# A change to a kernel

A Trainium2 kernel in Tile for eight cores. Each change is traced through the code before it is run; then its result is given, and at the end why.

## The inputs

From the reference program:

~~~python
kernel_name = 'mk_xattn_ffn_d1_seqx_r4_182020'
~~~

The reference program's inputs, by name, type and shape, before any split over the cores:

~~~text
x: bfloat16 [16, 256, 512]
ctx_2048: bfloat16 [16, 256, 512]
L0_xattn_ssm_kernel: bfloat16 [32, 512]
L0_xattn_D: bfloat16 [32]
L0_ffn_router_w: bfloat16 [512, 8]
L0_ffn_Wa: bfloat16 [8, 512, 128]
L0_ffn_Wb: bfloat16 [8, 128, 512]
~~~

## The kernel

This version passes the check below.

~~~python
from contextlib import ExitStack
import concourse.bass as bass
from concourse import mybir
from concourse.libnrt import (
    PhysicalAddress,
    get_dma_mask_from_physical,
    logical_to_physical_core_id,
)
from concourse.masks import make_identity
ALU = mybir.AluOpType
ACT = mybir.ActivationFunctionType
ENG = mybir.EngineType
BF, F16, F32 = mybir.dt.bfloat16, mybir.dt.float16, mybir.dt.float32
CORES = ("core_a", "core_b", "hbm")
H = 4
LT = 4
L = 512
NP = 576
NE = 8
SC = 1.0 / 32.0
def input_shard_spec():
    return {
        "x": (None, CORES, None),
        "ctx_2048": (None, CORES, None),
        "L0_xattn_ssm_kernel": (CORES, None),
        "L0_xattn_D": (CORES,),
    }
def pair_off(d):
    return sum(16 * (8 - k) for k in range(d))
def free_ap(t, offset, dims):
    a = t[:]
    return bass.AP(a.tensor, a.offset + offset, [a.ap[0], *[list(d) for d in dims]])
def kernel(tc, ins, outs):
    nc = tc.nc
    x_d, c_d = ins["x"], ins["ctx_2048"]
    ker_d, D_d = ins["L0_xattn_ssm_kernel"], ins["L0_xattn_D"]
    wr_d, wa_d, wb_d = ins["L0_ffn_router_w"], ins["L0_ffn_Wa"], ins["L0_ffn_Wb"]
    out_d = outs[0]
    with ExitStack() as es:
        cst = es.enter_context(tc.sbuf_pool(name="cst", bufs=1))
        wk = es.enter_context(tc.sbuf_pool(name="wk", bufs=2))
        pconv = es.enter_context(tc.psum_pool(name="pconv", bufs=2))
        ptr = es.enter_context(tc.psum_pool(name="ptr", bufs=2))
        pone = es.enter_context(tc.psum_pool(name="pone", bufs=1))
        pa = es.enter_context(tc.psum_pool(name="pa", bufs=2))
        every = cst.tile([128, 8, H, L], BF, name="every")
        cc = es.enter_context(
            tc.collective(replica_groups=[list(range(8))], shared_outs=[every[:]], sems=H)
        )
        nc.scalar.preload_act_table_set("natural_log_exp_and_others")
        kin = cst.tile([H, L], BF, name="kin")
        din = cst.tile([H, 1], BF, name="din")
        c_tok = [cst.tile([128, L], BF, name=f"c_tok{h}") for h in range(H)]
        x_tok = [cst.tile([128, L], BF, name=f"x_tok{h}") for h in range(H)]
        wr_b = cst.tile([128, LT, NE], BF, name="wr_b")
        wa = cst.tile([128, NE, LT, 128], BF, name="wa")
        wb = cst.tile([128, NE, L], BF, name="wb")
        strip = [cst.tile([128, L], F16, name=f"strip{h}") for h in range(H)]
        pad = cst.tile([H, 128 + L], F16, name="pad")
        def load_tok(eng, t, src, h):
            eng.dma_start(out=t[:], in_=src[:, h * 8 : h * 8 + 8, :].rearrange("b j l -> j b l"))
        nc.sync.dma_start(out=kin[:], in_=ker_d[:, :])
        nc.gpsimd.dma_start(out=din[:], in_=D_d[:].rearrange("(h o) -> h o", o=1))
        load_tok(nc.scalar, c_tok[0], c_d, 0)
        load_tok(nc.sync, x_tok[0], x_d, 0)
        load_tok(nc.gpsimd, c_tok[1], c_d, 1)
        eps_t = cst.tile([128, 1], F32, name="eps_t")
        nc.vector.memset(eps_t[:], 1e-5)
        c30 = cst.tile([128, 1], F32, name="c30")
        nc.vector.memset(c30[:], 15.0 * 0.6931471805599453)
        id_b = cst.tile([128, 128], BF, name="id_b")
        id_h = cst.tile([128, 128], F16, name="id_h")
        rev = cst.tile([128, 128], F16, name="rev")
        make_identity(nc, id_b[:])
        nc.vector.tensor_copy(id_h[:], id_b[:])
        nc.gpsimd.memset(rev[:], 0.0)
        nc.gpsimd.affine_select(
            out=rev[:], in_=rev[:], compare_op=ALU.not_equal, fill=1.0 / SC,
            base=-127, pattern=[[1, 128]], channel_multiplier=1,
        )
        nc.vector.memset(pad[:, L:], 0.0)
        nc.vector.tensor_copy(pad[:, 0:L], free_ap(kin, L - 1, [(-1, L)]))
        nc.vector.tensor_tensor(pad[:, L - 1 : L], kin[:, 0:1], din[:], ALU.add)
        for h in range(H):
            row = pad[h : h + 1, :]
            src = bass.AP(row.tensor, row.offset, [row.ap[0], [1, 128], [1, L]])
            (nc.sync if h % 2 == 0 else nc.scalar).dma_start(out=strip[h][:], in_=src)
        load_tok(nc.sync, x_tok[1], x_d, 1)
        load_tok(nc.sync, c_tok[2], c_d, 2)
        load_tok(nc.sync, x_tok[2], x_d, 2)
        load_tok(nc.sync, c_tok[3], c_d, 3)
        load_tok(nc.sync, x_tok[3], x_d, 3)
        nc.sync.dma_start(out=wr_b[:], in_=wr_d.rearrange("(p t) e -> p t e", t=LT))
        for g in range(2):
            nc.sync.dma_start(
                out=wa[:, g * 4 : g * 4 + 4],
                in_=wa_d[g * 4 : g * 4 + 4].rearrange("e (p t) r -> p e t r", t=LT),
            )
        for g in range(2):
            nc.sync.dma_start(
                out=wb[:, g * 4 : g * 4 + 4, :],
                in_=wb_d[g * 4 : g * 4 + 4].rearrange("e r o -> r e o"),
            )
        def rstd(out, var):
            ln = wk.tile([128, 1], F32, name="lnv")
            nc.scalar.activation(ln[:], var, ACT.Ln, bias=eps_t[:])
            nc.scalar.activation(out, ln[:], ACT.Exp, scale=-0.5)
        kvs, qTs, hTs, x2s, invs, ys = {}, {}, {}, {}, {}, {}
        def stage_a(h):
            cT = wk.tile([128, LT, 128], F16, name="cT")
            kv = wk.tile([128, LT, NP], F16, name="kv")
            pc = ptr.tile([128, LT, 128], BF, name="ptc", tag="ptr")
            for t in range(LT):
                nc.tensor.transpose(pc[:, t, :], c_tok[h][:, t * 128 : t * 128 + 128], id_b[:])
            nc.scalar.copy(cT[:], pc[:])
            nc.scalar.activation(kv[:, :, 0:128], pc[:], ACT.Square)
            for d in range(1, 8):
                n = 16 * (8 - d)
                o = pair_off(d)
                nc.vector.tensor_tensor(
                    kv[:, :, o : o + n], cT[:, :, 0:n], cT[:, :, 16 * d : 16 * d + n], ALU.mult
                )
            st = wk.tile([128, 6], F32, name="st1")
            mv = wk.tile([128, 2], F32, name="mv1")
            rs = wk.tile([128, 1], F32, name="rs1")
            nc.vector.bn_stats(st[:], x_tok[h][:])
            nc.vector.bn_aggr(mv[:], st[:])
            rstd(rs[:], mv[:, 1:2])
            q_tok = wk.tile([128, L], F16, name="q_tok")
            nc.vector.tensor_scalar(
                free_ap(q_tok, 127, [(128, LT), (-1, 128)]),
                x_tok[h][:].rearrange("p (t l) -> p t l", t=LT),
                mv[:, 0:1], rs[:], ALU.subtract, ALU.mult,
            )
            qT = wk.tile([128, LT, 128], F16, name="qT")
            pq = ptr.tile([128, LT, 128], F16, name="ptq", tag="ptr")
            for t in range(LT):
                nc.tensor.transpose(pq[:, t, :], q_tok[:, t * 128 : t * 128 + 128], id_h[:])
            nc.scalar.copy(qT[:], pq[:])
            kvs[h], qTs[h] = kv, qT
        def stage_b(h):
            kv, qT = kvs[h], qTs[h]
            P = wk.tile([128, LT, NP], F16, name="P")
            for lt in range(LT):
                for half in range(2):
                    c0 = half * 288
                    ps = pconv.tile([128, 288], F32, name="ps")
                    for s in range(lt + 1):
                        f0 = 384 - (lt - s) * 128
                        nc.tensor.matmul(
                            ps[:], lhsT=strip[h][:, f0 : f0 + 128], rhs=kv[:, s, c0 : c0 + 288],
                            start=s == 0, stop=s == lt,
                        )
                    nc.scalar.activation(P[:, lt, c0 : c0 + 288], ps[:], ACT.Copy, scale=SC)
            prod = wk.tile([128, LT, 8, 128], F16, name="prod")
            for d in range(8):
                n = 16 * (8 - d)
                o = pair_off(d)
                if d == 0:
                    nc.vector.tensor_tensor(prod[:, :, 0, :], P[:, :, 0:128], qT[:], ALU.mult)
                    continue
                a_out, b_out = d * 128 + 16 * d, (8 - d) * 128
                p2 = free_ap(P, o, [(NP, LT), (0, 2), (1, n)])
                if a_out < b_out:
                    o2 = free_ap(prod, a_out, [(1024, LT), (b_out - a_out, 2), (1, n)])
                    q2 = free_ap(qT, 0, [(128, LT), (16 * d, 2), (1, n)])
                else:
                    o2 = free_ap(prod, b_out, [(1024, LT), (a_out - b_out, 2), (1, n)])
                    q2 = free_ap(qT, 16 * d, [(128, LT), (-16 * d, 2), (1, n)])
                nc.vector.tensor_tensor(o2, p2, q2, ALU.mult)
            py = pone.tile([128, L], F32, name="py")
            nc.tensor.matmul(py[:], lhsT=id_b[:], rhs=x_tok[h][:], start=True, stop=False)
            for lt in range(LT):
                for k in range(8):
                    nc.tensor.matmul(
                        py[:, lt * 128 : lt * 128 + 128], lhsT=prod[:, lt, k, :], rhs=rev[:],
                        start=False, stop=(lt == LT - 1 and k == 7),
                    )
            st2 = wk.tile([128, 6], F32, name="st2")
            mv2 = wk.tile([128, 2], F32, name="mv2")
            rs2 = wk.tile([128, 1], F32, name="rs2")
            nc.vector.bn_stats(st2[:], py[:])
            nc.vector.bn_aggr(mv2[:], st2[:])
            rstd(rs2[:], mv2[:, 1:2])
            h_tok = wk.tile([128, L], F16, name="h_tok")
            nc.vector.tensor_scalar(
                h_tok[:], py[:], mv2[:, 0:1], rs2[:], ALU.subtract, ALU.mult
            )
            x2 = wk.tile([128, L], F32, name="x2", bufs=4)
            nc.scalar.copy(x2[:], py[:])
            nn = wk.tile([128, 1], F32, name="nn")
            n2 = wk.tile([128, 1], F32, name="n2")
            inv = wk.tile([128, 1], F32, name="inv", bufs=4)
            nc.vector.tensor_scalar(nn[:], mv2[:, 1:2], rs2[:], rs2[:], ALU.mult, ALU.mult)
            nc.vector.tensor_scalar(nn[:], nn[:], 512.0, 1e-24, ALU.mult, ALU.max)
            nc.scalar.activation(n2[:], nn[:], ACT.Ln, scale=float(2.0**30))
            nc.scalar.activation(inv[:], n2[:], ACT.Exp, scale=-0.5, bias=c30[:])
            hT = wk.tile([128, LT, 128], F16, name="hT", bufs=4)
            ph = ptr.tile([128, LT, 128], F16, name="pth", tag="ptr")
            for t in range(LT):
                nc.tensor.transpose(ph[:, t, :], h_tok[:, t::LT], id_h[:])
            nc.scalar.copy(hT[:], ph[:])
            hTs[h], x2s[h], invs[h] = hT, x2, inv
        def stage_c(h):
            hT, x2, inv = hTs[h], x2s[h], invs[h]
            pl = ptr.tile([128, NE], F32, name="pl", tag="ptr")
            for t in range(LT):
                nc.tensor.matmul(
                    pl[:], lhsT=hT[:, t, :], rhs=wr_b[:, t, :], start=t == 0, stop=t == LT - 1
                )
            v8 = wk.tile([128, 8], F32, name="v8")
            nm = wk.tile([128, 1], F32, name="nm")
            ex = wk.tile([128, NE], F32, name="ex")
            em = wk.tile([128, NE], F32, name="em")
            sm = wk.tile([128, 1], F32, name="sm")
            rr = wk.tile([128, 1], F32, name="rr")
            comb = wk.tile([128, NE], F16, name="comb")
            nc.vector.max(v8[:], pl[:])
            nc.vector.tensor_scalar(nm[:], v8[:, 0:1], inv[:], -1.0, ALU.mult, ALU.mult)
            nc.scalar.activation(ex[:], pl[:], ACT.Exp, scale=inv[:], bias=nm[:])
            nc.vector.scalar_tensor_tensor(
                em[:], pl[:], v8[:, 1:2], ex[:], ALU.is_ge, ALU.mult, accum_out=sm[:]
            )
            nc.vector.reciprocal(rr[:], sm[:])
            nc.vector.tensor_scalar(comb[:], em[:], rr[:], None, ALU.mult)
            aT = wk.tile([128, NE, 128], BF, name="aT")
            cB = wk.tile([128, NE, 128], F16, name="cB")
            for g in range(2):
                pat = pa.tile([128, 4, 128], F32, name="pat", tag="pa")
                for e in range(4):
                    for t in range(LT):
                        nc.tensor.matmul(
                            pat[:, e, :], lhsT=wa[:, g * 4 + e, t, :], rhs=hT[:, t, :],
                            start=t == 0, stop=t == LT - 1,
                        )
                pcb = pa.tile([128, 4, 128], F32, name="pcb", tag="pa")
                for e in range(4):
                    ee = g * 4 + e
                    nc.tensor.matmul(
                        pcb[:, e, :], lhsT=comb[:, ee : ee + 1].to_broadcast([128, 128]),
                        rhs=id_h[:], start=True, stop=True,
                    )
                nc.scalar.copy(cB[:, g * 4 : g * 4 + 4, :], pcb[:])
                nc.vector.tensor_tensor(
                    aT[:, g * 4 : g * 4 + 4, :], pat[:], cB[:, g * 4 : g * 4 + 4, :], ALU.mult
                )
            pf = pone.tile([128, L], F32, name="pf")
            for e in range(NE):
                nc.tensor.matmul(
                    pf[:], lhsT=aT[:, e, :], rhs=wb[:, e, :], start=e == 0, stop=e == NE - 1
                )
            y = wk.tile([128, L], BF, name="y", bufs=4)
            nc.vector.tensor_tensor(y[:], pf[:], x2[:], ALU.add)
            ys[h] = y
        o5 = out_d.rearrange("b (r h j) l -> r h j b l", r=8, h=H)
        def gather(h):
            for arm in tc.SwitchCoreId([ENG.Pool, ENG.SP], n=128):
                rank = arm.logical % 8
                base = arm.logical - rank
                phys = [logical_to_physical_core_id(base + r, arm.node_id_4) for r in range(8)]
                if rank:
                    pa0 = PhysicalAddress.from_phys(phys[0], node_id=arm.node_id_4)
                    cc.remote_dma(
                        every[:, rank, h, :], ys[h][:], remote_sem=cc.sems[h],
                        pid=pa0.pnc, routing_id=pa0.rid,
                        dma_engine_mask=get_dma_mask_from_physical(phys[rank], phys[0]),
                    )
                else:
                    inc = sum(
                        get_dma_mask_from_physical(phys[r], phys[0]).bit_count()
                        for r in range(1, 8)
                    )
                    if h == 0:
                        cc.wait_entry_barrier(synchronizes=[every[:]])
                    nc.sync.dma_start(out=o5[0, h], in_=ys[h][:])
                    cc.wait_inc(cc.sems[h], inc, acquire=[every[:, :, h, :]])
                    for r in range(1, 8):
                        nc.sync.dma_start(out=o5[r, h], in_=every[:, r, h, :])
        stage_a(0)
        stage_a(1)
        stage_b(0)
        stage_a(2)
        stage_b(1)
        stage_a(3)
        stage_b(2)
        stage_b(3)
        for h in range(H):
            stage_c(h)
            gather(h)
~~~

## The check

Each version is built for the chip and then run in the instruction-level simulator with its race detector on. The run must end, and the outputs must be finite and agree with the reference within bounds. A version can fail by a data race, a semaphore race, a deadlock, NaN or inf, wrong values, a read of memory that it has not written, or a refusal by the build. The simulator fills memory that was never written with NaN and refuses most reads of bytes that still belong to an earlier tile. Tile gives a tile its slot at its first write; tiles of one tag take their slots in the order in which the code first writes them, while other ready work may be reordered; a deadlock over slots is found when the kernel is built. The race detector takes semaphore waits and drains, with what follows from them, as order. Queue order serves between TensorE's matmuls and transposes, except in the row-tile case below; on another engine it does not order a compute instruction's write after an earlier compute instruction's read, whatever the distance. It also counts as data races, when nothing orders them, two engines on one PSUM bank and 32-partition quadrant, reads included; two matmuls from different row tiles of one tiling mode into one bank and quadrant; and two Pool instructions in which different Q7 cores both read or both write the same 16 partitions, the cores being counted from each operand's start partition. A wait on an engine's compute instruction covers its earlier compute instructions. Most reads of SBUF or PSUM bytes last written under another tensor's name are refused, padding included.

## Change 1, to the kernel above

~~~diff
--- before.py
+++ after.py
@@ -25,8 +25,10 @@
         "L0_xattn_ssm_kernel": (CORES, None),
         "L0_xattn_D": (CORES,),
     }
-def pair_off(d):
-    return sum(16 * (8 - k) for k in range(d))
+GROUPS = ((0, 1, 7), (2, 6, 3, 5, 4))
+GW = [sum(16 * (8 - d) for d in g) for g in GROUPS]
+def pair_off(g, d):
+    return sum(16 * (8 - k) for k in GROUPS[g][: GROUPS[g].index(d)])
 def free_ap(t, offset, dims):
     a = t[:]
     return bass.AP(a.tensor, a.offset + offset, [a.ap[0], *[list(d) for d in dims]])
@@ -38,7 +40,7 @@
     out_d = outs[0]
     with ExitStack() as es:
         cst = es.enter_context(tc.sbuf_pool(name="cst", bufs=1))
-        wk = es.enter_context(tc.sbuf_pool(name="wk", bufs=2))
+        wk = es.enter_context(tc.sbuf_pool(name="wk", bufs=4))
         pconv = es.enter_context(tc.psum_pool(name="pconv", bufs=2))
         ptr = es.enter_context(tc.psum_pool(name="ptr", bufs=2))
         pone = es.enter_context(tc.psum_pool(name="pone", bufs=1))
@@ -47,32 +49,30 @@
         cc = es.enter_context(
             tc.collective(replica_groups=[list(range(8))], shared_outs=[every[:]], sems=H)
         )
-        nc.scalar.preload_act_table_set("natural_log_exp_and_others")
         kin = cst.tile([H, L], BF, name="kin")
         din = cst.tile([H, 1], BF, name="din")
         c_tok = [cst.tile([128, L], BF, name=f"c_tok{h}") for h in range(H)]
         x_tok = [cst.tile([128, L], BF, name=f"x_tok{h}") for h in range(H)]
         wr_b = cst.tile([128, LT, NE], BF, name="wr_b")
-        wa = cst.tile([128, NE, LT, 128], BF, name="wa")
-        wb = cst.tile([128, NE, L], BF, name="wb")
+        wa = [cst.tile([128, 4, LT, 128], BF, name=f"wa{g}") for g in range(2)]
+        wb = [cst.tile([128, 4, L], BF, name=f"wb{g}") for g in range(2)]
         strip = [cst.tile([128, L], F16, name=f"strip{h}") for h in range(H)]
         pad = cst.tile([H, 128 + L], F16, name="pad")
-        def load_tok(eng, t, src, h):
-            eng.dma_start(out=t[:], in_=src[:, h * 8 : h * 8 + 8, :].rearrange("b j l -> j b l"))
-        nc.sync.dma_start(out=kin[:], in_=ker_d[:, :])
-        nc.gpsimd.dma_start(out=din[:], in_=D_d[:].rearrange("(h o) -> h o", o=1))
-        load_tok(nc.scalar, c_tok[0], c_d, 0)
-        load_tok(nc.sync, x_tok[0], x_d, 0)
-        load_tok(nc.gpsimd, c_tok[1], c_d, 1)
-        eps_t = cst.tile([128, 1], F32, name="eps_t")
-        nc.vector.memset(eps_t[:], 1e-5)
-        c30 = cst.tile([128, 1], F32, name="c30")
-        nc.vector.memset(c30[:], 15.0 * 0.6931471805599453)
+        def load_tok(t, src, h):
+            nc.sync.dma_start(
+                out=t[:], in_=src[:, h * 8 : h * 8 + 8, :].rearrange("b j l -> j b l")
+            )
+        nc.scalar.dma_start(out=kin[:], in_=ker_d[:, :])
+        load_tok(c_tok[0], c_d, 0)
+        nc.scalar.dma_start(out=din[:], in_=D_d[:].rearrange("(h o) -> h o", o=1))
+        load_tok(c_tok[1], c_d, 1)
+        load_tok(x_tok[0], x_d, 0)
+        nc.scalar.preload_act_table_set("natural_log_exp_and_others")
         id_b = cst.tile([128, 128], BF, name="id_b")
         id_h = cst.tile([128, 128], F16, name="id_h")
         rev = cst.tile([128, 128], F16, name="rev")
         make_identity(nc, id_b[:])
-        nc.vector.tensor_copy(id_h[:], id_b[:])
+        make_identity(nc, id_h[:])
         nc.gpsimd.memset(rev[:], 0.0)
         nc.gpsimd.affine_select(
             out=rev[:], in_=rev[:], compare_op=ALU.not_equal, fill=1.0 / SC,
@@ -81,128 +81,150 @@
         nc.vector.memset(pad[:, L:], 0.0)
         nc.vector.tensor_copy(pad[:, 0:L], free_ap(kin, L - 1, [(-1, L)]))
         nc.vector.tensor_tensor(pad[:, L - 1 : L], kin[:, 0:1], din[:], ALU.add)
-        for h in range(H):
+        def load_strip(h):
             row = pad[h : h + 1, :]
             src = bass.AP(row.tensor, row.offset, [row.ap[0], [1, 128], [1, L]])
-            (nc.sync if h % 2 == 0 else nc.scalar).dma_start(out=strip[h][:], in_=src)
-        load_tok(nc.sync, x_tok[1], x_d, 1)
-        load_tok(nc.sync, c_tok[2], c_d, 2)
-        load_tok(nc.sync, x_tok[2], x_d, 2)
-        load_tok(nc.sync, c_tok[3], c_d, 3)
-        load_tok(nc.sync, x_tok[3], x_d, 3)
+            nc.sync.dma_start(out=strip[h][:], in_=src)
+        load_strip(0)
+        load_strip(1)
+        load_tok(c_tok[2], c_d, 2)
+        load_tok(x_tok[1], x_d, 1)
+        load_tok(c_tok[3], c_d, 3)
+        load_tok(x_tok[2], x_d, 2)
+        load_strip(2)
+        load_tok(x_tok[3], x_d, 3)
+        load_strip(3)
         nc.sync.dma_start(out=wr_b[:], in_=wr_d.rearrange("(p t) e -> p t e", t=LT))
         for g in range(2):
             nc.sync.dma_start(
-                out=wa[:, g * 4 : g * 4 + 4],
-                in_=wa_d[g * 4 : g * 4 + 4].rearrange("e (p t) r -> p e t r", t=LT),
+                out=wa[g][:], in_=wa_d[g * 4 : g * 4 + 4].rearrange("e (p t) r -> p e t r", t=LT)
             )
         for g in range(2):
             nc.sync.dma_start(
-                out=wb[:, g * 4 : g * 4 + 4, :],
-                in_=wb_d[g * 4 : g * 4 + 4].rearrange("e r o -> r e o"),
-            )
-        def rstd(out, var):
-            ln = wk.tile([128, 1], F32, name="lnv")
-            nc.scalar.activation(ln[:], var, ACT.Ln, bias=eps_t[:])
-            nc.scalar.activation(out, ln[:], ACT.Exp, scale=-0.5)
-        kvs, qTs, hTs, x2s, invs, ys = {}, {}, {}, {}, {}, {}
-        def stage_a(h):
+                out=wb[g][:], in_=wb_d[g * 4 : g * 4 + 4].rearrange("e r o -> r e o")
+            )
+        cTs, kvs, qs, qTs, Ps, prods, pys = {}, {}, {}, {}, {}, {}, {}
+        hs, hTs, x2s, invs, combs, rrs, pats, aTs, ys = {}, {}, {}, {}, {}, {}, {}, {}, {}
+        def CT(h):
             cT = wk.tile([128, LT, 128], F16, name="cT")
-            kv = wk.tile([128, LT, NP], F16, name="kv")
+            kv = [wk.tile([128, LT, GW[g]], F16, name=f"kv{g}") for g in range(2)]
             pc = ptr.tile([128, LT, 128], BF, name="ptc", tag="ptr")
             for t in range(LT):
                 nc.tensor.transpose(pc[:, t, :], c_tok[h][:, t * 128 : t * 128 + 128], id_b[:])
             nc.scalar.copy(cT[:], pc[:])
-            nc.scalar.activation(kv[:, :, 0:128], pc[:], ACT.Square)
-            for d in range(1, 8):
-                n = 16 * (8 - d)
-                o = pair_off(d)
-                nc.vector.tensor_tensor(
-                    kv[:, :, o : o + n], cT[:, :, 0:n], cT[:, :, 16 * d : 16 * d + n], ALU.mult
-                )
+            nc.scalar.activation(kv[0][:, :, 0:128], pc[:], ACT.Square)
+            cTs[h], kvs[h] = cT, kv
+        def KV(h, eng):
+            cT = cTs[h]
+            for g in range(2):
+                for d in GROUPS[g]:
+                    if d == 0:
+                        continue
+                    n, o = 16 * (8 - d), pair_off(g, d)
+                    eng.tensor_tensor(
+                        kvs[h][g][:, :, o : o + n], cT[:, :, 0:n], cT[:, :, 16 * d : 16 * d + n],
+                        ALU.mult,
+                    )
+        def LN(h):
             st = wk.tile([128, 6], F32, name="st1")
             mv = wk.tile([128, 2], F32, name="mv1")
             rs = wk.tile([128, 1], F32, name="rs1")
             nc.vector.bn_stats(st[:], x_tok[h][:])
             nc.vector.bn_aggr(mv[:], st[:])
-            rstd(rs[:], mv[:, 1:2])
+            nc.vector.tensor_scalar(rs[:], mv[:, 1:2], 1e-5, -0.5, ALU.add, ALU.pow)
             q_tok = wk.tile([128, L], F16, name="q_tok")
             nc.vector.tensor_scalar(
                 free_ap(q_tok, 127, [(128, LT), (-1, 128)]),
                 x_tok[h][:].rearrange("p (t l) -> p t l", t=LT),
                 mv[:, 0:1], rs[:], ALU.subtract, ALU.mult,
             )
+            qs[h] = q_tok
+        def QT(h):
             qT = wk.tile([128, LT, 128], F16, name="qT")
             pq = ptr.tile([128, LT, 128], F16, name="ptq", tag="ptr")
             for t in range(LT):
-                nc.tensor.transpose(pq[:, t, :], q_tok[:, t * 128 : t * 128 + 128], id_h[:])
+                nc.tensor.transpose(pq[:, t, :], qs[h][:, t * 128 : t * 128 + 128], id_h[:])
             nc.scalar.copy(qT[:], pq[:])
-            kvs[h], qTs[h] = kv, qT
-        def stage_b(h):
-            kv, qT = kvs[h], qTs[h]
-            P = wk.tile([128, LT, NP], F16, name="P")
-            for lt in range(LT):
-                for half in range(2):
-                    c0 = half * 288
-                    ps = pconv.tile([128, 288], F32, name="ps")
+            qTs[h] = qT
+        def V(h):
+            P = [wk.tile([128, LT, GW[g]], F16, name=f"P{g}") for g in range(2)]
+            for g in range(2):
+                for lt in range(LT):
+                    ps = pconv.tile([128, 320], F32, name="ps")
                     for s in range(lt + 1):
                         f0 = 384 - (lt - s) * 128
                         nc.tensor.matmul(
-                            ps[:], lhsT=strip[h][:, f0 : f0 + 128], rhs=kv[:, s, c0 : c0 + 288],
-                            start=s == 0, stop=s == lt,
+                            ps[:, 0 : GW[g]], lhsT=strip[h][:, f0 : f0 + 128],
+                            rhs=kvs[h][g][:, s, :], start=s == 0, stop=s == lt,
                         )
-                    nc.scalar.activation(P[:, lt, c0 : c0 + 288], ps[:], ACT.Copy, scale=SC)
-            prod = wk.tile([128, LT, 8, 128], F16, name="prod")
-            for d in range(8):
-                n = 16 * (8 - d)
-                o = pair_off(d)
-                if d == 0:
-                    nc.vector.tensor_tensor(prod[:, :, 0, :], P[:, :, 0:128], qT[:], ALU.mult)
-                    continue
-                a_out, b_out = d * 128 + 16 * d, (8 - d) * 128
-                p2 = free_ap(P, o, [(NP, LT), (0, 2), (1, n)])
-                if a_out < b_out:
-                    o2 = free_ap(prod, a_out, [(1024, LT), (b_out - a_out, 2), (1, n)])
-                    q2 = free_ap(qT, 0, [(128, LT), (16 * d, 2), (1, n)])
-                else:
-                    o2 = free_ap(prod, b_out, [(1024, LT), (a_out - b_out, 2), (1, n)])
-                    q2 = free_ap(qT, 16 * d, [(128, LT), (-16 * d, 2), (1, n)])
-                nc.vector.tensor_tensor(o2, p2, q2, ALU.mult)
+                    nc.scalar.activation(P[g][:, lt, :], ps[:, 0 : GW[g]], ACT.Copy, scale=SC)
+            Ps[h] = P
+        def PR(h):
+            qT = qTs[h]
+            prods[h] = [
+                wk.tile([128, LT, len(GROUPS[g]), 128], F16, name=f"prod{g}") for g in range(2)
+            ]
+            for g in range(2):
+                P, prod, w = Ps[h][g], prods[h][g], 128 * len(GROUPS[g])
+                for d in GROUPS[g]:
+                    n, o = 16 * (8 - d), pair_off(g, d)
+                    if d == 0:
+                        nc.vector.tensor_tensor(
+                            prod[:, :, 0, :], P[:, :, 0:128], qT[:], ALU.mult
+                        )
+                        continue
+                    a_out = GROUPS[g].index(d) * 128 + 16 * d
+                    b_out = GROUPS[g].index(8 - d) * 128
+                    p2 = free_ap(P, o, [(GW[g], LT), (0, 2), (1, n)])
+                    if a_out < b_out:
+                        o2 = free_ap(prod, a_out, [(w, LT), (b_out - a_out, 2), (1, n)])
+                        q2 = free_ap(qT, 0, [(128, LT), (16 * d, 2), (1, n)])
+                    else:
+                        o2 = free_ap(prod, b_out, [(w, LT), (a_out - b_out, 2), (1, n)])
+                        q2 = free_ap(qT, 16 * d, [(128, LT), (-16 * d, 2), (1, n)])
+                    nc.vector.tensor_tensor(o2, p2, q2, ALU.mult)
+        def R(h):
             py = pone.tile([128, L], F32, name="py")
             nc.tensor.matmul(py[:], lhsT=id_b[:], rhs=x_tok[h][:], start=True, stop=False)
-            for lt in range(LT):
-                for k in range(8):
-                    nc.tensor.matmul(
-                        py[:, lt * 128 : lt * 128 + 128], lhsT=prod[:, lt, k, :], rhs=rev[:],
-                        start=False, stop=(lt == LT - 1 and k == 7),
-                    )
+            for g in range(2):
+                ns = len(GROUPS[g])
+                for k in range(ns):
+                    for lt in range(LT):
+                        nc.tensor.matmul(
+                            py[:, lt * 128 : lt * 128 + 128], lhsT=prods[h][g][:, lt, k, :],
+                            rhs=rev[:], start=False,
+                            stop=g == 1 and lt == LT - 1 and k == ns - 1,
+                        )
+            pys[h] = py
+        def N(h):
+            py = pys[h]
             st2 = wk.tile([128, 6], F32, name="st2")
             mv2 = wk.tile([128, 2], F32, name="mv2")
             rs2 = wk.tile([128, 1], F32, name="rs2")
+            nb2 = wk.tile([128, 1], F32, name="nb2")
             nc.vector.bn_stats(st2[:], py[:])
             nc.vector.bn_aggr(mv2[:], st2[:])
-            rstd(rs2[:], mv2[:, 1:2])
+            nc.vector.tensor_scalar(rs2[:], mv2[:, 1:2], 1e-5, -0.5, ALU.add, ALU.pow)
+            nc.vector.tensor_scalar(nb2[:], mv2[:, 0:1], rs2[:], -1.0, ALU.mult, ALU.mult)
             h_tok = wk.tile([128, L], F16, name="h_tok")
-            nc.vector.tensor_scalar(
-                h_tok[:], py[:], mv2[:, 0:1], rs2[:], ALU.subtract, ALU.mult
-            )
-            x2 = wk.tile([128, L], F32, name="x2", bufs=4)
+            nc.scalar.activation(h_tok[:], py[:], ACT.Identity, scale=rs2[:], bias=nb2[:])
+            x2 = wk.tile([128, L], F32, name="x2")
             nc.scalar.copy(x2[:], py[:])
             nn = wk.tile([128, 1], F32, name="nn")
-            n2 = wk.tile([128, 1], F32, name="n2")
-            inv = wk.tile([128, 1], F32, name="inv", bufs=4)
-            nc.vector.tensor_scalar(nn[:], mv2[:, 1:2], rs2[:], rs2[:], ALU.mult, ALU.mult)
-            nc.vector.tensor_scalar(nn[:], nn[:], 512.0, 1e-24, ALU.mult, ALU.max)
-            nc.scalar.activation(n2[:], nn[:], ACT.Ln, scale=float(2.0**30))
-            nc.scalar.activation(inv[:], n2[:], ACT.Exp, scale=-0.5, bias=c30[:])
-            hT = wk.tile([128, LT, 128], F16, name="hT", bufs=4)
+            inv = wk.tile([128, 1], F32, name="inv")
+            nc.gpsimd.tensor_scalar(nn[:], mv2[:, 1:2], rs2[:], rs2[:], ALU.mult, ALU.mult)
+            nc.gpsimd.tensor_scalar(nn[:], nn[:], 512.0, 1e-24, ALU.mult, ALU.max)
+            nc.gpsimd.tensor_scalar(inv[:], nn[:], -0.5, None, ALU.pow)
+            hs[h], x2s[h], invs[h] = h_tok, x2, inv
+        def HT(h):
+            hT = wk.tile([128, LT, 128], F16, name="hT")
             ph = ptr.tile([128, LT, 128], F16, name="pth", tag="ptr")
             for t in range(LT):
-                nc.tensor.transpose(ph[:, t, :], h_tok[:, t::LT], id_h[:])
+                nc.tensor.transpose(ph[:, t, :], hs[h][:, t::LT], id_h[:])
             nc.scalar.copy(hT[:], ph[:])
-            hTs[h], x2s[h], invs[h] = hT, x2, inv
-        def stage_c(h):
-            hT, x2, inv = hTs[h], x2s[h], invs[h]
+            hTs[h] = hT
+        def RT(h):
+            hT, inv = hTs[h], invs[h]
             pl = ptr.tile([128, NE], F32, name="pl", tag="ptr")
             for t in range(LT):
                 nc.tensor.matmul(
@@ -211,7 +233,6 @@
             v8 = wk.tile([128, 8], F32, name="v8")
             nm = wk.tile([128, 1], F32, name="nm")
             ex = wk.tile([128, NE], F32, name="ex")
-            em = wk.tile([128, NE], F32, name="em")
             sm = wk.tile([128, 1], F32, name="sm")
             rr = wk.tile([128, 1], F32, name="rr")
             comb = wk.tile([128, NE], F16, name="comb")
@@ -219,38 +240,44 @@
             nc.vector.tensor_scalar(nm[:], v8[:, 0:1], inv[:], -1.0, ALU.mult, ALU.mult)
             nc.scalar.activation(ex[:], pl[:], ACT.Exp, scale=inv[:], bias=nm[:])
             nc.vector.scalar_tensor_tensor(
-                em[:], pl[:], v8[:, 1:2], ex[:], ALU.is_ge, ALU.mult, accum_out=sm[:]
+                comb[:], pl[:], v8[:, 1:2], ex[:], ALU.is_ge, ALU.mult, accum_out=sm[:]
             )
             nc.vector.reciprocal(rr[:], sm[:])
-            nc.vector.tensor_scalar(comb[:], em[:], rr[:], None, ALU.mult)
-            aT = wk.tile([128, NE, 128], BF, name="aT")
-            cB = wk.tile([128, NE, 128], F16, name="cB")
-            for g in range(2):
-                pat = pa.tile([128, 4, 128], F32, name="pat", tag="pa")
+            combs[h], rrs[h] = comb, rr
+        def WA(h):
+            pats[h] = [pa.tile([128, 4, 128], F32, name="pat") for g in range(2)]
+            for g in range(2):
                 for e in range(4):
                     for t in range(LT):
                         nc.tensor.matmul(
-                            pat[:, e, :], lhsT=wa[:, g * 4 + e, t, :], rhs=hT[:, t, :],
+                            pats[h][g][:, e, :], lhsT=wa[g][:, e, t, :], rhs=hTs[h][:, t, :],
                             start=t == 0, stop=t == LT - 1,
                         )
-                pcb = pa.tile([128, 4, 128], F32, name="pcb", tag="pa")
-                for e in range(4):
-                    ee = g * 4 + e
-                    nc.tensor.matmul(
-                        pcb[:, e, :], lhsT=comb[:, ee : ee + 1].to_broadcast([128, 128]),
-                        rhs=id_h[:], start=True, stop=True,
-                    )
-                nc.scalar.copy(cB[:, g * 4 : g * 4 + 4, :], pcb[:])
+        def CB(h):
+            cB = wk.tile([128, NE, 128], F16, name="cB")
+            aTs[h] = wk.tile([128, NE, 128], BF, name="aT")
+            pcb = ptr.tile([128, NE, 128], F16, name="pcb", tag="ptr")
+            for e in range(NE):
+                nc.tensor.transpose(
+                    pcb[:, e, :], combs[h][:, e : e + 1].to_broadcast([128, 128]), id_h[:]
+                )
+            for g in range(2):
+                nc.scalar.copy(cB[:, g * 4 : g * 4 + 4, :], pcb[:, g * 4 : g * 4 + 4, :])
                 nc.vector.tensor_tensor(
-                    aT[:, g * 4 : g * 4 + 4, :], pat[:], cB[:, g * 4 : g * 4 + 4, :], ALU.mult
+                    aTs[h][:, g * 4 : g * 4 + 4, :], pats[h][g][:], cB[:, g * 4 : g * 4 + 4, :],
+                    ALU.mult,
                 )
+        def WB(h):
             pf = pone.tile([128, L], F32, name="pf")
             for e in range(NE):
                 nc.tensor.matmul(
-                    pf[:], lhsT=aT[:, e, :], rhs=wb[:, e, :], start=e == 0, stop=e == NE - 1
+                    pf[:], lhsT=aTs[h][:, e, :], rhs=wb[e // 4][:, e % 4, :],
+                    start=e == 0, stop=e == NE - 1,
                 )
-            y = wk.tile([128, L], BF, name="y", bufs=4)
-            nc.vector.tensor_tensor(y[:], pf[:], x2[:], ALU.add)
+            y = wk.tile([128, L], BF, name="y")
+            nc.vector.scalar_tensor_tensor(
+                y[:], pf[:], rrs[h][:], x2s[h][:], ALU.mult, ALU.add
+            )
             ys[h] = y
         o5 = out_d.rearrange("b (r h j) l -> r h j b l", r=8, h=H)
         def gather(h):
@@ -276,14 +303,60 @@
                     cc.wait_inc(cc.sems[h], inc, acquire=[every[:, :, h, :]])
                     for r in range(1, 8):
                         nc.sync.dma_start(out=o5[r, h], in_=every[:, r, h, :])
-        stage_a(0)
-        stage_a(1)
-        stage_b(0)
-        stage_a(2)
-        stage_b(1)
-        stage_a(3)
-        stage_b(2)
-        stage_b(3)
-        for h in range(H):
-            stage_c(h)
-            gather(h)
+        pool, vec = nc.gpsimd, nc.vector
+        CT(0)
+        KV(0, vec)
+        CT(1)
+        LN(0)
+        V(0)
+        QT(0)
+        KV(1, vec)
+        CT(2)
+        KV(2, pool)
+        PR(0)
+        LN(1)
+        V(1)
+        QT(1)
+        CT(3)
+        KV(3, pool)
+        R(0)
+        PR(1)
+        N(0)
+        LN(2)
+        V(2)
+        QT(2)
+        HT(0)
+        RT(0)
+        R(1)
+        PR(2)
+        N(1)
+        LN(3)
+        WA(0)
+        CB(0)
+        QT(3)
+        V(3)
+        WB(0)
+        gather(0)
+        HT(1)
+        RT(1)
+        R(2)
+        PR(3)
+        N(2)
+        WA(1)
+        CB(1)
+        WB(1)
+        gather(1)
+        HT(2)
+        RT(2)
+        R(3)
+        N(3)
+        WA(2)
+        CB(2)
+        WB(2)
+        gather(2)
+        HT(3)
+        RT(3)
+        WA(3)
+        CB(3)
+        WB(3)
+        gather(3)
~~~

### Trace

1. Hunks, in order.
   - `GROUPS`, `GW` and `pair_off(g, d)` replace the single 576-column pair layout.
   - `wk` goes from 2 to 4 buffers.
   - `wa` and `wb` become two tiles each, `wa0/1` and `wb0/1`; the load order and issuing engines change; `eps_t` and `c30` go.
   - `id_h` is built by `make_identity` instead of a copy, and the strip loads all move to `nc.sync`.
   - The stages split into CT, KV, LN, QT, V, PR, R, N, HT, RT, WA, CB, WB. `kv`, `P` and `prod` become two tiles each, and `ps` widens to [128, 320].
   - Ln/Exp become `ALU.pow`, part of it on GpSimd. `h_tok` moves to ScalarE.
   - `comb` is left unnormalised, and `rr` is applied at `y`.
   - `pcb` becomes an F16 tile of tag `ptr` filled by transposes; pool `pa` now holds only `pat`.
   - The final call list interleaves heads, with gathers in the middle.

2. Group arithmetic. `GW[0]` = 128+112+16 = 256 and `GW[1]` = 96+32+80+48+64 = 320, in total 576 = NP. The offsets are d=0:0, 1:128, 7:240, and in group 1 d=2:0, 6:96, 3:128, 5:208, 4:256. `KV` writes every range for d≠0, and `kv[0][:, :, 0:128]` comes from the Square in `CT`. So both kv tiles are fully written before `rhs=kvs[h][g][:, s, :]` reads them.

3. Is `prod` fully covered? Slot d needs positions 16d..127 from `a_out` of d, and 0..16d-1 from `b_out` of 8-d, whose n is 16d. The partner must lie in the same group: 1↔7, 2↔6, 3↔5, 4↔4. All do.
   - d=1: a_out=144, b_out=256, so the step is 112 with n=112.
   - d=7: a_out=368, b_out=128, the else branch, n=16; q starts at 112 and steps by -112, so b gets qT[112:] and a gets qT[0:16]. That is right.
   - d=6: a_out=128+96=224, b_out=0, n=32.
   - d=5: a_out=464, b_out=256.
   - d=4: a_out=576, b_out=512, step 64, n=64, which fills slot 4.
   
   The row steps `w` = 384 and 640 match the tile shapes. `R` sums all slots against the same `rev`, so slot order is free.

4. PSUM. The tags are ps×2, ptr×2, py, pf and pat×2: eight banks. `ps` is 1280 bytes. `pcb` is 8·128·2 = 2048 bytes, exactly one bank. Group 0 writes and reads only `ps[:, 0 : GW[g]]`, so columns 256..319 are never read unwritten. The first matmul into each `ps` has `start` true over those same columns.

5. Accumulation in `R`. The first matmul starts over all 512 columns of `py`. The later ones have `start=False` on 128-column parts whose bits are set, whatever the k/lt order. Other groups use other banks, and the Trainium skill's PSUM page limits the clearing to the bank and quadrants written. In `WA`, four expert groups share a bank, but each finishes its four t before the next starts. The next start clears bits, not data, so finished sums stay.

6. Is the `pcb` transpose right? in[p, j] = comb[p, e], so out[j, p] = comb[p, e], the same as the old broadcast matmul with `id_h`. Input and output are both F16. Each output run is 128 contiguous elements at a 256-byte offset, so the pairs are aligned words, the safe case on the PSUM page. The step-0 column operand already served as `lhsT` in the old code; whether the builder's transpose adds a restriction is not in the printed lines.

7. Slot deadlock. The `ptr` first writes run CT0, CT1, QT0, CT2, QT1, CT3, QT2, HT0, RT0, CB0, QT3, HT1, and so on. Every `ptr` tile's readers stand inside the same function as its writes, so two tiles later all earlier readers precede in code. `py`: R(0), N(0), R(1), N(1), R(2), N(2), R(3), N(3); each `N` precedes the next `R`. `pat`: WA(0), CB(0), then WA(1). Each wk tag is created once per head, four tiles in four slots, so no SBUF slot is reused. No cycle forms.

8. Producers against consumers in the call list.
   - PR(0) follows V(0) and QT(0).
   - V(2) follows KV(2, pool).
   - V(3) and QT(3) come before PR(3), and LN(3) comes before QT(3).
   - R(2) follows PR(2).
   - WA(0) and CB(0) follow HT(0) and RT(0).
   - The strip and weight loads all stand above the stages.
   
   Every read follows a named write in code, so Tile has the dependency.

9. Operands on GpSimd. `KV(…, pool)` has cT and kv in SBUF, F16. `nn` and `inv` read `mv2` and `rs2`, all SBUF; none touches PSUM, which GpSimd cannot reach. Could two Pool instructions cross Q7 cores? Every operand starts at partition 0, so core k always has its own 16 partitions. The chain nn→nn→inv also carries Tile's waits. The Trainium skill does not say whether Pool implements `pow`; this stays a small build risk.

10. Values. rs = (var+1e-5)^-0.5 equals the old exp(-0.5 ln). inv = nn^-0.5; the old form, exp(-0.5·ln(2^30·nn)+15 ln 2), is the same, and nn ≥ 1e-24 keeps it finite. h = rs2·py - mean·rs2, by ACTIVATE as scale·in+bias. The maximum of ex is 1 and is_ge keeps the top two, so sm ≥ 1 and F16 `comb` is in range. The path through `wa`, `cB` and `wb` is linear, so multiplying `pf` by `rr` at the end is equal. `sm` stays F32, so a low-precision check on the accumulator has nothing plain to refuse.

11. VectorE operands: `scalar_tensor_tensor(y, pf, rr, x2)` and aT = pat·cB each have one PSUM tensor and one SBUF tensor. `py` is read by VectorE in `bn_stats` and by ScalarE twice. Can the ScalarE copy `x2` meet `bn_stats` on the bank? Tile serialises same-bank accesses of two engines within a tensor, so no.

12. SBUF. The cst tiles: 32768 + 1024 + 4096 + 4096 + 64 + 8192 + 8192 + 4096 + 1280 + 768, about 64.6 KB. One wk set: 1024+2048+2560+4608+1024+1024+8192+1024+2048+1024+4096+1024 plus about 480, some 30.2 KB; times four is 120.7 KB. The total of about 185 KB lies below the roughly 208 KiB usable (212,992 bytes).

13. Gathers in the middle. On rank 0, `cc.wait_inc(cc.sems[h], …)` may hold SP, and possibly Pool, until the seven peers send. Is there a cycle with N(2) or N(3) on Pool after it? Peers send once their own ys[h] exists, which needs nothing from rank 0's N(2). Gather(0) needs only WB(0), already independent of later Pool work. All input loads stand before the first gather on SP. The semaphores are one per h, and `inc` is unchanged. No cycle and no shared semaphore.

14. Removed lines: `eps_t` and `c30` have no reader left. `every`, `wait_entry_barrier` at h == 0 and the acquires are untouched.

15. Weighing: no fault was found. The riskiest new accesses are the regrouped `prod` writes, closed by `b_out = GROUPS[g].index(8 - d) * 128` with partners in one group, and the F16 `pcb`, which fits one bank. What remains open is a build refusal of Pool `pow` or of the broadcast transpose. The forecast is a pass.

Verdict before the run: it passes the check (chance of passing: 81 in 100).

### Result

The version was refused by the build.

~~~text
AssertionError: tensor_scalar on nc.gpsimd: op0=pow and op1=bypass must each be one of bypass, add, subtract, mult, max, min, is_equal, is_gt, is_ge, is_le, is_lt, the Pool engine's TENSOR_SCALAR op set (neuron-cc: NCC_IXCG966 "Instruction engine check failed (Pool)"; a bit-vector op pair is a Vector-engine-only form there, NCC_IBIR766). not_equal and the bit-vector ops run on nc.vector.tensor_scalar; divide, pow, mod and abs_max on neither engine's tensor_scalar
~~~

## Trying a fix

The message refuses `tensor_scalar` on `nc.gpsimd` with `op0=pow` and `op1=bypass`. That is the `inv` line of `N`, `nc.gpsimd.tensor_scalar(inv[:], nn[:], -0.5, None, ALU.pow)`, the only Pool call with that pair. Steps 9 and 15 left Pool `pow` as an open build risk. The message's last clause goes further: `pow` is on neither engine's `tensor_scalar`. So moving `inv` to `nc.vector` is no cure, and the `rs` line of `LN` and the `rs2` line of `N` carry the same slip. A repair has to supply x^-0.5 three times without a `pow` in `tensor_scalar`. The Ln and Exp activations of the passing kernel do so, with `eps_t` and `c30` as biases. The two Pool lines that make `nn` use only `mult` and `max`, both listed, and stay.

~~~diff
--- before.py
+++ after.py
@@ -69,4 +69,8 @@
         load_tok(x_tok[0], x_d, 0)
         nc.scalar.preload_act_table_set("natural_log_exp_and_others")
+        eps_t = cst.tile([128, 1], F32, name="eps_t")
+        nc.vector.memset(eps_t[:], 1e-5)
+        c30 = cst.tile([128, 1], F32, name="c30")
+        nc.vector.memset(c30[:], 15.0 * 0.6931471805599453)
         id_b = cst.tile([128, 128], BF, name="id_b")
         id_h = cst.tile([128, 128], F16, name="id_h")
@@ -106,4 +110,8 @@
         cTs, kvs, qs, qTs, Ps, prods, pys = {}, {}, {}, {}, {}, {}, {}
         hs, hTs, x2s, invs, combs, rrs, pats, aTs, ys = {}, {}, {}, {}, {}, {}, {}, {}, {}
+        def rstd(out, var):
+            ln = wk.tile([128, 1], F32, name="lnv")
+            nc.scalar.activation(ln[:], var, ACT.Ln, bias=eps_t[:])
+            nc.scalar.activation(out, ln[:], ACT.Exp, scale=-0.5)
         def CT(h):
             cT = wk.tile([128, LT, 128], F16, name="cT")
@@ -132,5 +140,5 @@
             nc.vector.bn_stats(st[:], x_tok[h][:])
             nc.vector.bn_aggr(mv[:], st[:])
-            nc.vector.tensor_scalar(rs[:], mv[:, 1:2], 1e-5, -0.5, ALU.add, ALU.pow)
+            rstd(rs[:], mv[:, 1:2])
             q_tok = wk.tile([128, L], F16, name="q_tok")
             nc.vector.tensor_scalar(
@@ -205,5 +213,5 @@
             nc.vector.bn_stats(st2[:], py[:])
             nc.vector.bn_aggr(mv2[:], st2[:])
-            nc.vector.tensor_scalar(rs2[:], mv2[:, 1:2], 1e-5, -0.5, ALU.add, ALU.pow)
+            rstd(rs2[:], mv2[:, 1:2])
             nc.vector.tensor_scalar(nb2[:], mv2[:, 0:1], rs2[:], -1.0, ALU.mult, ALU.mult)
             h_tok = wk.tile([128, L], F16, name="h_tok")
@@ -212,8 +220,10 @@
             nc.scalar.copy(x2[:], py[:])
             nn = wk.tile([128, 1], F32, name="nn")
+            n2 = wk.tile([128, 1], F32, name="n2")
             inv = wk.tile([128, 1], F32, name="inv")
             nc.gpsimd.tensor_scalar(nn[:], mv2[:, 1:2], rs2[:], rs2[:], ALU.mult, ALU.mult)
             nc.gpsimd.tensor_scalar(nn[:], nn[:], 512.0, 1e-24, ALU.mult, ALU.max)
-            nc.gpsimd.tensor_scalar(inv[:], nn[:], -0.5, None, ALU.pow)
+            nc.scalar.activation(n2[:], nn[:], ACT.Ln, scale=float(2.0**30))
+            nc.scalar.activation(inv[:], n2[:], ACT.Exp, scale=-0.5, bias=c30[:])
             hs[h], x2s[h], invs[h] = h_tok, x2, inv
         def HT(h):
~~~

No `pow` is left, and each replacement is an activation form that the passing kernel already used. The new tiles are single columns, small beside the room above 185 KB. `lnv` is written eight times over four slots, but each reader follows its writer at once in `rstd`, so no slot cycle forms. What remains is a second refusal that the first hid, chiefly of the broadcast transpose in `CB` or of the pointer scalars on Pool; that risk is moderate. Chance of passing: 80 in 100.

The patched version passed the check.

The run confirms that the build accepts the patched version and that it passes the check in the simulator; it was not run on a chip. The patch cures the fault. It gives up the `pow` form of the three inverse roots, each now a Ln and an Exp on ScalarE, and keeps the rest of the change. The two VectorE replacements were not tested apart from the Pool one, so the run does not prove that they were needed.

## Why change 1 failed

The deciding rule, taken from the message, is that an engine's `tensor_scalar` accepts only the ops in that engine's own set, whatever the operands and the formula. The version before the change kept inside it: its `tensor_scalar` calls used only subtract, mult and max, and every inverse root went through Ln and Exp on ScalarE. Why the Pool line was reported, although the `LN` line stands earlier in the code, the message does not say.

On a chip. The build refuses this version, so no program exists and nothing reaches a chip.

The trace in hindsight. Step 9 met the deciding line and left it: "this stays a small build risk." The same step listed the chain nn→nn→inv and tested only memory and cores, not the op. Step 10 checked `pow` for its arithmetic alone, and step 11, on VectorE operands, never asked about the `ALU.pow` lines in `LN` and `N`. Step 15 named the Pool refusal as open, yet forecast a pass.

The diff showed the sign: the kernel before the change has no `ALU.pow` anywhere and forms each inverse root by Ln and Exp, while the change adds three `pow` lines on two engines. That does not prove the refusal, but it makes the op unproven on both engines.

The broadcast transpose, the other open risk, is kept in the patched version and was accepted.

Step 13 was wrong that `cc.wait_inc` may itself hold SP, and possibly Pool: as called here it only declares that the semaphore will gain a count and holds no engine. This core's later accesses to the `acquire` buffers wait for that count, here the `nc.sync` DMAs that read `every[:, r, h, :]`. The step's finding of no cycle stands.

To carry over. When a change moves arithmetic to another engine or brings in an ALU op the kernel did not use, check that op against the engine's op set for that instruction, as well as the operands and the formula. For `tensor_scalar`, the message rules out `pow` on Pool and on VectorE.
